# A change to a kernel

A Trainium2 kernel in raw Bass. Each change is traced through the code before it is run; then its result is given, and at the end why.

## The inputs

The reference program's inputs, by name, type and shape:

~~~text
x: float32 [16, 64, 256]
ctx_2048: float32 [16, 64, 256]
L0_xattn_w_in: float32 [192, 64]
L0_xattn_b_in: float32 [192]
L0_xattn_w_out: float32 [64, 64]
L0_xattn_b_out: float32 [64]
L0_xattn_w_ct: float32 [64, 64]
L0_xattn_b_ct: float32 [64]
L0_ffn_gate_w: float32 [8, 256]
L0_ffn_w1: float32 [8, 128, 256]
L0_ffn_w2: float32 [8, 256, 128]
L0_ffn_w3: float32 [8, 128, 256]
L0_ffn_ws1: float32 [128, 256]
L0_ffn_ws2: float32 [256, 128]
L0_ffn_ws3: float32 [128, 256]
~~~

## The kernel

This version passes the check below. Parts that the changes do not touch are left out, as marked.

~~~python
from contextlib import ExitStack
import concourse.bass as bass
from concourse import mybir
F32 = mybir.dt.float32
BF16 = mybir.dt.bfloat16
U32 = mybir.dt.uint32
ALU = mybir.AluOpType
ACT = mybir.ActivationFunctionType
P = 128
B, C, T = 16, 64, 256
PAIRS = B * C // P
HALVES = 4 * PAIRS
H, D = 8, 8
HG = 4
BAND = 64
W = P + BAND
NE, INTER = 8, 128
PARTS = 3
SPAN = PARTS * D
MROW = 96
EPS = 1e-5
NEG = -3.0e38
SLOTS = 5
LOADS = 3
TURNS = 2 * PARTS - 1
LOOP_LO, LOOP_HI = 2, PAIRS - 2
def experts_of(s):
    return [NE] if s == 0 else [2 * s - 2, 2 * s - 1]
class Link:
    def __init__(self, eng, sem):
        self.eng, self.sem, self.base, self.n = eng, sem, 0, 0
    def __call__(self, ins):
        self.n += 1
        ins.then_inc(self.sem, 1)
        return self.n
    def wait(self, n=None, wait_ge=None):
        (wait_ge or type(self.eng).wait_ge)(self.eng, self.sem, self.base + (n or self.n))
    def enter(self, i, per):
        self.start, self.per = self.base + self.n, per
        self.base, self.n = (i - LOOP_LO) * per + self.start, 0
    def leave(self):
        assert self.n == self.per, f"{self.n} links in an iteration"
        self.base, self.n = self.start + (LOOP_HI - LOOP_LO) * self.per, 0
HELD = {mybir.EngineType.SP: "sync", mybir.EngineType.Pool: "pool", mybir.EngineType.DVE: "vector", mybir.EngineType.PE: "tensor",
        mybir.EngineType.Activation: "scalar"}
def build(nc, x, ctx_in, w_qkT, b_qk, w_vT, b_v, w_oT, b_o, w_ct, b_ct, gate_wT, w1T, w3T, w2T, ws1T, ws3T, ws2T, out):
    with ExitStack() as st:
        def sb(name, shape, dt=F32):
            return st.enter_context(nc.sbuf_tensor(name, shape, dt))
        def ps(name, shape):
            return st.enter_context(nc.psum_tensor(name, shape, F32))
        def sem(name):
            return st.enter_context(nc.semaphore(name))
# ... lines 54 to 59 left out
        q_dram = nc.dram_tensor("q_parts", (2, PARTS, D * H, T), BF16, kind="Internal").ap()
        k_dram = nc.dram_tensor("k_parts", (2, TURNS, D * H, T), BF16, kind="Internal").ap()
        wqk = sb("wqk", [P, 2, P])
        bqk = sb("bqk", [P, 2])
        wv = sb("wv", [P, P])
        bv = sb("bv", [P, 2, P])
        wo = sb("wo", [P, 2, C])
        wct = sb("wct", [P, P])
        bct = sb("bct", [P, 1])
        gw = sb("gw", [P, 2, NE])
        w1 = sb("w1", [P, 2, (NE + 1) * INTER])
        w3 = sb("w3", [P, 2, (NE + 1) * INTER])
        w2 = sb("w2", [P, NE + 1, T])
# ... lines 73 to 83 left out
        qs = sb("qs", [P, 4, HG, T], BF16)
        ks = sb("ks", [P, 4, HG, T], BF16)
# ... lines 86 to 114 left out
        NAMES = """x_in ctx_in w_qk_in w_v_in w_o_in w_ct_in w_gate_in w_ffn_in parts_out row_in crow_in out_done
# ... lines 116 to 121 left out
        S = {n: sem(n) for n in NAMES}
        loaded = [sem(f"loaded{j}") for j in range(4)]
        def hold(eng, sem, value):
            eng.wait_ge(sem, value).then_inc(S["held_" + HELD[eng.engine]], 1)
        def wait(eng, s, r, value, alone=False):
            i, low = r
            if value(low) > 0:
                (hold if alone or eng.engine == mybir.EngineType.SP else type(eng).wait_ge)(eng, S[s] if isinstance(s, str) else s, value(i))
        def run(eng, body, link=None, per=0):
            for i in range(-1, LOOP_LO):
                body((i, i))
            with eng.Fori(LOOP_LO, LOOP_HI) as i:
                if link:
                    link.enter(i, per)
                body((i, LOOP_LO))
                if link:
                    link.leave()
            for i in range(LOOP_HI, PAIRS + 2):
                body((i, i))
        def has_half(k):
            return 0 <= k < HALVES
        def has_pair(p):
            return 0 <= p < PAIRS
        block = st.enter_context(nc.Block())
        @block.sync
        def _(sp):
            sp.dma_start(xin[:, :], x[0:P, :]).then_inc(S["x_in"], 16)
            sp.wait_ge(S["zeros_ready"], 2)
            for b in range(2):
                c = slice(C * b, C * b + C)
                for t in range(2):
                    sp.dma_start(wqk[c, t, c], w_qkT[:, C * t:C * t + C]).then_inc(S["w_qk_in"], 16)
                    sp.dma_start(bqk[c, t:t + 1], b_qk[C * t:C * t + C, :]).then_inc(S["w_qk_in"], 16)
            for b in range(2):
                c = slice(C * b, C * b + C)
                sp.dma_start(wv[c, c], w_vT).then_inc(S["w_v_in"], 16)
                for kt in range(2):
                    sp.dma_start(bv[:, kt, c], b_v.to_broadcast([P, C])).then_inc(S["w_v_in"], 16)
            def stacks(i, low, off):
                slot = off % 4
                b, hh = slot // 2, slot % 2
                pair = (i + off // 4, low + off // 4)
                wait(sp, "st_done", (i, low), lambda i: 4 * (4 * i + off - 4 + 1))
                wait(sp, "parts_out", pair, lambda p: 16 * 4 * (p + 1))
                if pair[1] == 0:
                    sp.wait_ge(S["zeros_ready"], 6)
                    sp.wait_ge(S["ks_ready"], 1)
                for dst, src, turn in ((qs, q_dram, 0), (ks, k_dram, D)):
                    v0 = src[b].rearrange("a (d h) t -> (a d) (h t)", h=H)[0:SPAN, HG * hh * T:HG * (hh + 1) * T]
                    three = bass.AP(tensor=v0.tensor, offset=v0.offset, ap=[[turn * H * T, PARTS], [H * T, SPAN], [1, HG * T]])
                    sp.dma_start(dst[0:PARTS * SPAN, slot, :, :].rearrange("r h t -> r (h t)"), three).then_inc(loaded[slot], 16)
                sp.dma_start(qs[MROW:MROW + PARTS, slot, :, :], zrows[:, :].rearrange("a (h t) -> a h t", h=HG)).then_inc(loaded[slot], 16)
            def body(r):
                i, low = r
                for j in range(4):
# ... lines 177 to 182 left out
                    if has_half(klow + 1):
                        off = j + 1
                        slot, par = off % 4, off % 2
                        wait(sp, "mt_ready", r, lambda i: 4 * i + off + 1)
                        dst = qs[MROW:MROW + PARTS, slot, :, :].rearrange("a h (q t) -> a (h q) t", q=2)
                        sp.dma_start(dst, mt[:, par, :]).then_inc(S["row_in"], 16)
                    if j == 1 and has_half(klow + 3):
                        stacks(i, low, j + 3)
                    if j == 2 and has_pair(low):
                        wait(sp, "x2_ready", r, lambda i: i)
                        sp.dma_start(ctx[:, :], ctx_in[bass.ds(i * P, P), :]).then_inc(S["ctx_in"], 16)
                        sp.dma_start(xres[:, :], x[bass.ds(i * P, P), :]).then_inc(S["ctx_in"], 16)
                    if j == 0 and has_pair(low + 1):
                        wait(sp, "parts_ready", r, lambda i: i + 2)
                        wait(sp, "dup_ready", r, lambda i: i + 2)
                        wait(sp, loaded[3], r, lambda i: 16 * LOADS * (i + 1))
                        for b in range(2):
                            for t, (dram, n) in enumerate(((q_dram, PARTS), (k_dram, TURNS))):
                                sp.dma_start(dram[b].rearrange("a r t -> r a t"),
                                             parts[C * b:C * b + C, t, 0:n, :]).then_inc(S["parts_out"], 16)
# ... lines 203 to 205 left out
                    if j == 3 and has_pair(low - 1):
                        wait(sp, "combt_ready", r, lambda i: i)
                        wait(sp, "cb_ready", r, lambda i: i - 1)
                        sp.dma_start(crow[:, :].rearrange("a (e t) -> a e t", e=NE), combT[:, :]).then_inc(S["crow_in"], 16)
            run(sp, body)
            sp.wait_ge(S["out_done"], 16 * PAIRS)
        @block.scalar
        def _(act):
            act.wait_ge(S["zeros_ready"], 4)
            for h in range(H):
                act.dma_start(wo[32 * (h % HG):32 * (h % HG) + D, h // HG, :], w_oT[D * h:D * h + D, :]).then_inc(S["w_o_in"], 16)
            act.dma_start(wo[D:D + 1, 0, :], b_o).then_inc(S["w_o_in"], 16)
            for b in range(2):
                c = slice(C * b, C * b + C)
                act.dma_start(wct[c, c], w_ct).then_inc(S["w_ct_in"], 16)
                act.dma_start(bct[c, :], b_ct).then_inc(S["w_ct_in"], 16)
            act.dma_start(gw[:, :, :], gate_wT.rearrange("(c p) e -> p c e", p=P)).then_inc(S["w_gate_in"], 16)
            for w_sb, big, shared in ((w1, w1T, ws1T), (w3, w3T, ws3T)):
                act.dma_start(w_sb[:, :, 0:NE * INTER], big.rearrange("(c p) e -> p c e", p=P)).then_inc(S["w_ffn_in"], 16)
                act.dma_start(w_sb[:, :, NE * INTER:], shared.rearrange("(c p) e -> p c e", p=P)).then_inc(S["w_ffn_in"], 16)
            act.dma_start(w2[:, 0:NE, :], w2T).then_inc(S["w_ffn_in"], 16)
            act.dma_start(w2[:, NE, :], ws2T).then_inc(S["w_ffn_in"], 16)
            def exp(r, j, n):
                i, low = r
                kt, g0 = n // 2, 2 * (n % 2)
                wait(act, "st_done", r, lambda i: 4 * (4 * i + j) + n + 1)
                if n == 0:
                    wait(act, "pv_done", r, lambda i: 4 * i + j - 1)
                act.activation(pt[:, j % 2, kt, g0:g0 + 2, :], st_ps[:, n % 2, 0:2 * W].rearrange("p (h w) -> p h w", h=2),
                               ACT.Exp, scale=float(D) ** -0.5).then_inc(S["exp_done"], 1)
            def max_rows(r, j):
                wait(act, "mt_done", r, lambda i: 4 * i + j + 2)
                if has_half(4 * r[1] + j):
                    wait(act, "st_done", r, lambda i: 4 * (4 * i + j) + 1)
                wait(act, "row_in", r, lambda i: 16 * (4 * i + j))
                act.copy(mt[:, (j + 1) % 2, :], st_ps[0:PARTS * 2 * HG, 0, 2 * W:]).then_inc(S["mt_ready"], 1)
            def tanh(r, o, s):
                n = len(experts_of(s)) * P
                wait(act, "up_done", r, lambda i: SLOTS * (i + o) + s + 1)
                wait(act, "hidden_ready", r, lambda i: SLOTS * (i + o) + s)
                act.activation(th[:, 0:n], h_ps[:, 0:n], ACT.Tanh, scale=0.5).then_inc(S["tanh_done"], 1)
            def body(r):
                i, low = r
                mid, tail, new = has_pair(low - 1), has_pair(low - 2), has_pair(low + 1)
                for j in range(4):
# ... lines 251 to 258 left out
                    if j == 0 and new:
                        wait(act, "qk_done", r, lambda i: i + 2)
                        wait(act, "parts_out", r, lambda i: 16 * 4 * (i + 1))
                        for t in range(2):
                            act.activation(parts[:, t, 0, :], m_ps[:, T * t:T * t + T], ACT.Identity,
                                           bias=bqk[:, t:t + 1]).then_inc(S["part1_ready"], 1)
                    if here:
                        exp(r, j, 1)
# ... lines 267 to 286 left out
                    if j == 2 and mid:
                        wait(act, "gt_done", r, lambda i: i)
                        act.copy(gT[:, :], m_ps[0:NE, 0:P]).then_inc(S["gt_ready"], 1)
                        tanh(r, -1, 0)
                    if j == 3 and mid:
                        tanh(r, -1, 2)
                        wait(act, "combt_done", r, lambda i: i)
                        wait(act, "crow_in", r, lambda i: 16 * (i - 1))
                        act.copy(combT[:, :], m_ps[0:NE, 0:P]).then_inc(S["combt_ready"], 1)
                    if here:
                        exp(r, j, 3)
# ... lines 298 to 301 left out
            run(act, body)
        @block.gpsimd
        def _(pool):
            link = Link(pool, S["pool_link"])
            link(pool.memset(mhalf[:, :], -0.5))
            link.wait()
            def constants():
                link(pool.memset(ks[:, :, :, :].rearrange("p a b c -> p (a b c)").bitcast(U32), 0))
                link(pool.memset(ident[:, :], 0.0))
                link(pool.memset(identb[:, :], 0.0))
                link(pool.memset(band[:, :, :], 0.0))
                link.wait()
                pool.memset(ks[MROW:MROW + PARTS, :, :, :], -1.0).then_inc(S["ks_ready"], 1)
                pool.wait_ge(S["ks_ready"], 1)
                for sign in (1, -1):
                    for t in range(2):
                        link(pool.affine_select(out=band[:, t, :], in_=band[:, t, :], compare_op=ALU.is_ge, fill=NEG,
                                                base=BAND + sign * (BAND - P) * t, pattern=[[sign, W]],
                                                channel_multiplier=-sign))
                    link.wait()
                for t in (ident, identb):
                    pool.affine_select(out=t[:, :], in_=t[:, :], compare_op=ALU.not_equal, fill=1.0, base=0,
                                       pattern=[[-1, P]], channel_multiplier=1).then_inc(S["ident_ready"], 1)
            def normalize(r, p, n, src, ve, nm, rs, dst, used):
                wait(pool, f"ve{n}_ready", r, lambda i: i + p + 1)
                pool.tensor_tensor(rs[:, :], ve[:, :], mhalf[:, :], ALU.pow).then_inc(S[f"rs{n}_ready"], 1)
                wait(pool, used, r, lambda i: i + p)
                wait(pool, f"rs{n}_ready", r, lambda i: i + p + 1, alone=True)
                pool.tensor_scalar(dst[:, :], src[:, :], nm[:, 0:1], rs[:, 0:1], ALU.add,
                                   ALU.mult).then_inc(S["xn_ready" if n == 1 else "xn2_ready"], 1)
            def band_cut(r, j, kt):
                wait(pool, "exp_done", r, lambda i: 4 * (4 * i + j) + 2 * kt + 2, alone=True)
                edge = BAND * (1 + kt)
                low_side = pt[:, j % 2, kt, :, 0:edge]
                high_side = pt[:, j % 2, kt, :, edge:W]
                pool.affine_select(out=low_side, in_=low_side, compare_op=ALU.is_ge, fill=0.0,
                                   base=BAND - BAND * kt, pattern=[[0, HG], [1, edge]],
                                   channel_multiplier=-1).then_inc(S["band_done"], 1)
                pool.affine_select(out=high_side, in_=high_side, compare_op=ALU.is_ge, fill=0.0,
                                   base=BAND + BAND * kt - edge, pattern=[[0, HG], [-1, W - edge]],
                                   channel_multiplier=1).then_inc(S["band_done"], 1)
            def spread(r, o):
                wait(pool, "gated_ready", r, lambda i: 4 * (i + o))
                wait(pool, "crow_in", r, lambda i: 16 * (i + o + 1), alone=True)
                pool.partition_broadcast(cb[:, :], crow[:, :], P).then_inc(S["cb_ready"], 1)
            def weigh(r, o, s):
                e0 = experts_of(s)[0]
                if s == 1:
                    wait(pool, "cb_ready", r, lambda i: i + o + 1)
                wait(pool, "hidden_ready", r, lambda i: SLOTS * (i + o) + s + 1)
                wait(pool, "down_done", r, lambda i: SLOTS * (i + o) + s - 1)
                pool.tensor_tensor(gwt[:, s % 2, :, :].rearrange("p e t -> p (e t)"), g[:, s % 2, :],
                                   cb[:, e0 * P:(e0 + 2) * P], ALU.mult).then_inc(S["gated_ready"], 1)
            def body(r):
                i, low = r
                mid, tail = has_pair(low - 1), has_pair(low - 2)
                for j in range(4):
                    here = has_half(4 * low + j)
                    if j == 0 and low == -1:
                        normalize(r, 1, 1, xin, ve1, nm1, rs1, xn, "v_done")
                        constants()
                    if j == 0 and tail:
                        weigh(r, -2, 1)
                    if j == 1 and tail:
                        weigh(r, -2, 3)
                    if here:
                        band_cut(r, j, 0)
                    if j == 0 and has_pair(low + 1):
                        wait(pool, "parts_out", r, lambda i: 16 * 4 * (i + 1))
                        wait(pool, "part2_ready", r, lambda i: i + 2)
                        pool.tensor_tensor(parts[:, :, 2, :], rest[:, :, :], parts[:, :, 1, :],
                                           ALU.subtract).then_inc(S["parts_ready"], 1)
                    if j == 0 and tail:
                        weigh(r, -2, 2)
                    if j == 1 and mid:
                        normalize(r, -1, 2, x2, ve2, nm2, rs2, xn2, "xt_done")
                    if j == 1 and tail:
                        weigh(r, -2, 4)
                    if j == 3 and has_pair(low + 2):
# ... lines 381 to 383 left out
                    if j == 3 and mid:
                        spread(r, -1)
            run(pool, body)
        @block.vector
        def _(dve):
            link = Link(dve, S["dve_link"])
            dve.memset(wqk[:, :, :], 0.0).then_inc(S["zeros_ready"], 1)
            dve.memset(wv[:, :], 0.0).then_inc(S["zeros_ready"], 1)
            dve.memset(wo[:, :, :], 0.0).then_inc(S["zeros_ready"], 1)
            dve.memset(wct[:, :], 0.0).then_inc(S["zeros_ready"], 1)
            dve.memset(zrows[:, :].bitcast(U32), 0).then_inc(S["zeros_ready"], 1)
            def norm_stats(src, stat, mv, ve, nm, ready):
                link(dve.bn_stats(stat[:, :], src[:, :]))
                link.wait(wait_ge=hold)
                link(dve.bn_aggr(mv[:, :], stat[:, :]))
                link.wait()
                dve.tensor_scalar(nm[:, :], mv[:, 0:1], -1.0, None, ALU.mult)
                dve.tensor_scalar(ve[:, :], mv[:, 1:2], EPS, None, ALU.add).then_inc(S[ready], 1)
            def row_max(r, j, n):
                qt = n // 2
                wait(dve, "s_done", r, lambda i: 4 * (4 * i + j + 2) + n + 1, alone=True)
                for hd in range(2):
                    col = 2 * (2 * (n % 2) + hd) + qt
                    ins = dve.tensor_tensor_reduce(masked[:, 2 * n + hd, :], s_ps[:, n % 2, W * hd:W * hd + W], band[:, qt, :], 1.0, NEG,
                                                   ALU.add, ALU.max, mx[:, j % 2, col:col + 1])
                ins.then_inc(S["max_done"], 1)
            def max_head(r, j):
                wait(dve, "mt_done", r, lambda i: 4 * i + j + 1)
                wait(dve, "max_done", r, lambda i: 4 * (4 * i + j + 3))
                dve.tensor_copy(mparts[:, j % 2, 0, :], mx[:, j % 2, :]).then_inc(S["head_ready"], 1)
            def max_part(r, j, step):
                q = j % 2
                if step == 0:
                    wait(dve, "mparts_ready", r, lambda i: 4 * i + j + 2)
                    wait(dve, "head_ready", r, lambda i: 4 * i + j + 3)
                    dve.tensor_tensor(mrest[:, :], mx[:, q, :], mparts[:, q, 0, :], ALU.subtract).then_inc(S["mrest_ready"], 1)
                if step == 1:
                    wait(dve, "mrest_ready", r, lambda i: 4 * i + j + 3)
                    dve.tensor_copy(mparts[:, q, 1, :], mrest[:, :]).then_inc(S["mid_ready"], 1)
                if step == 2:
                    wait(dve, "mid_ready", r, lambda i: 4 * i + j + 3)
                    dve.tensor_tensor(mparts[:, q, 2, :], mrest[:, :], mparts[:, q, 1, :], ALU.subtract).then_inc(S["mparts_ready"], 1)
            def divide_turn(r, b, p):
                wait(dve, "pv_done", r, lambda i: 4 * (i + p) + 2 * b + 2)
                dve.transpose(o1[:, :, :].rearrange("p a b -> p (a b)"), pv_ps[:, :]).then_inc(S["pv_read"], 1)
            def divide_recip(r, b, p):
                wait(dve, "pv_read", r, lambda i: 2 * (i + p) + b + 1)
                link(dve.reciprocal(rden[:, :], o1[:, :, D]))
            def divide(r, b, p):
                link(dve.tensor_tensor(o2[:, :, 0:D], o1[:, :, 0:D], rden[:, :].unsqueeze(2).to_broadcast([P, 16, D]), ALU.mult))
            def divide_back(r, b, p):
                wait(dve, "o_done", r, lambda i: i + p)
                dve.transpose(oT[:, b, :], o2[:, :, :].rearrange("p a b -> p (a b)")).then_inc(S["oT_ready"], 1)
            def hidden(r, o, s):
                n = len(experts_of(s)) * P
                wait(dve, "tanh_done", r, lambda i: SLOTS * (i + o) + s + 1)
                link(dve.scalar_tensor_tensor(out=u[:, 0:n], in0=th[:, 0:n], scalar=1.0, in1=h_ps[:, 0:n],
                                              op0=ALU.add, op1=ALU.mult))
                link.wait()
                if s == 0:
                    wait(dve, "down_done", r, lambda i: SLOTS * (i + o))
                    dst = gwt[:, 0, 0, :]
                else:
                    wait(dve, "gated_ready", r, lambda i: 4 * (i + o) + max(s - 2, 0))
                    dst = g[:, s % 2, 0:n]
                dve.scalar_tensor_tensor(out=dst, in0=u[:, 0:n], scalar=0.5, in1=h_ps[:, 2 * P:2 * P + n],
                                         op0=ALU.mult, op1=ALU.mult).then_inc(S["hidden_ready"], 1)
            def first_rest(r):
                wait(dve, "part1_ready", r, lambda i: 2 * (i + 2))
                wait(dve, "parts_ready", r, lambda i: i + 1)
                for t in range(2):
                    ins = dve.scalar_tensor_tensor(out=rest[:, t, :], in0=m_ps[:, T * t:T * t + T],
                                                   scalar=bqk[:, t:t + 1], in1=parts[:, t, 0, :],
                                                   op0=ALU.add, op1=ALU.subtract)
                ins.then_inc(S["rest_ready"], 1)
            def part_copies(r):
                wait(dve, "part2_ready", r, lambda i: i + 2)
                wait(dve, "parts_out", r, lambda i: 16 * 4 * (i + 1))
                dve.tensor_copy(parts[:, 1, PARTS:TURNS, :], parts[:, 1, 0:TURNS - PARTS, :]).then_inc(S["dup_ready"], 1)
            def next_v(r):
                if r[1] == -1:
                    dve.wait_ge(S["w_v_in"], 16 * 6)
                wait(dve, "v_done", r, lambda i: i + 2)
                wait(dve, "v_ready", r, lambda i: i + 1)
                dve.tensor_tensor(vnext[:, :, :].rearrange("p a d -> p (a d)"), m_ps[:, 0:2 * P],
                                  bv[:, :, :].rearrange("p a d -> p (a d)"), ALU.add).then_inc(S["vnext_ready"], 1)
            def gate(r):
                wait(dve, "ctx_in", r, lambda i: 32 * i)
                wait(dve, "ct_done", r, lambda i: i - 1)
                wait(dve, "o_done", r, lambda i: i)
                dve.scalar_tensor_tensor(out=y[:, :], in0=m_ps[:, 0:T], scalar=0.0, in1=ctx[:, :],
                                         op0=ALU.max, op1=ALU.mult).then_inc(S["y_ready"], 1)
            def residual(r):
                if r[1] == 1:
                    dve.wait_ge(S["w_ct_in"], 16 * 4)
                wait(dve, "x2k_ready", r, lambda i: i - 1)
                wait(dve, "xn2_ready", r, lambda i: i - 1)
                wait(dve, "ct_done", r, lambda i: i)
                dve.scalar_tensor_tensor(out=x2[:, :], in0=m_ps[:, 0:T], scalar=bct[:, 0:1], in1=xres[:, :],
                                         op0=ALU.add, op1=ALU.add).then_inc(S["x2_ready"], 1)
                wait(dve, "x2_ready", r, lambda i: i)
                norm_stats(x2, stat2, mv2, ve2, nm2, "ve2_ready")
            def result(r):
                wait(dve, "x2k_ready", r, lambda i: i - 1)
                wait(dve, "out_done", r, lambda i: 16 * (i - 2))
                wait(dve, "down_done", r, lambda i: SLOTS * (i - 1))
                dve.tensor_tensor(res[:, :], y_ps[:, 0:T], x2k[:, :], ALU.add).then_inc(S["res_ready"], 1)
            def body(r):
                i, low = r
                mid, tail, new = has_pair(low - 1), has_pair(low - 2), has_pair(low + 1)
                for j in range(4):
                    ahead = has_half(4 * low + j + 2)
                    b, p = {0: (1, -1), 3: (0, 0)}.get(j, (0, -99))
                    ends = has_pair(low + p)
                    if ahead:
                        row_max(r, j, 0)
                    if j == 0 and low == -1:
                        dve.wait_ge(S["x_in"], 16)
                        norm_stats(xin, stat1, mv1, ve1, nm1, "ve1_ready")
                        dve.memset(qs[:, :, :, :].rearrange("p a b c -> p (a b c)").bitcast(U32), 0).then_inc(S["zeros_ready"], 1)
                        dve.memset(v[:, :, :, :, :], 1.0).then_inc(S["consts_ready"], 1)
                        dve.memset(o2[:, :, :], 1.0).then_inc(S["consts_ready"], 1)
                        for e in range(NE):
                            dve.memset(iota8[:, e:e + 1], float(e)).then_inc(S["consts_ready"], 1)
                        dve.wait_ge(S["consts_ready"], 2 + NE)
                        dve.wait_ge(S["ident_ready"], 2)
                        dve.wait_ge(S["w_qk_in"], 16 * 8)
                    if j == 0 and ahead:
                        row_max(r, j, 1)
                    if j == 0 and new:
                        first_rest(r)
                    if j == 3 and mid:
                        wait(dve, "gexp_ready", r, lambda i: i)
# ... lines 517 to 576 left out
                    if j == 0 and new:
                        part_copies(r)
                    if ahead:
                        max_part(r, j, 2)
                    if j == 0 and tail:
                        hidden(r, -2, 3)
                    if j == 0 and new:
                        next_v(r)
                    if j == 1 and tail:
                        hidden(r, -2, 4)
                    if j == 2 and mid:
                        hidden(r, -1, 0)
                        wait(dve, "g_done", r, lambda i: i, alone=True)
                        link(dve.max(gtop[:, :], m_ps[:, 0:NE]))
                        link.wait()
                        dve.tensor_scalar(gdif[:, :], m_ps[:, 0:NE], gtop[:, 0:1], None,
                                          ALU.subtract).then_inc(S["gdif_ready"], 1)
                    if j == 3 and mid:
# ... lines 595 to 597 left out
        def _(pe):
            def scores(r, j, n):
                slot, qt, g0 = (j + 2) % 4, n // 2, 2 * (n % 2)
                if n == 0:
                    wait(pe, loaded[slot], r, lambda i: 16 * LOADS * (i + (j + 2) // 4 + 1))
                wait(pe, "max_done", r, lambda i: 4 * (4 * i + j + 2) + n - 1)
                for hd in range(2):
                    ins = pe.matmul(s_ps[:, n % 2, W * hd:W * hd + W], qs[:, slot, g0 + hd, P * qt:P * qt + P],
                                    ks[:, slot, g0 + hd, BAND * qt:BAND * qt + W], start=True, stop=True)
                ins.then_inc(S["s_done"], 1)
            def scores_t(r, j, n):
# ... lines 609 to 614 left out
                for hd in range(2):
                    ins = pe.matmul(st_ps[:, n % 2, W * hd:W * hd + W], ks[:, j, g0 + hd, P * kt:P * kt + P],
                                    qs[:, j, g0 + hd, BAND * kt:BAND * kt + W], start=True, stop=True)
                ins.then_inc(S["st_done"], 1)
            def turn_max(r, j):
                wait(pe, "exp_done", r, lambda i: 4 * (4 * i + j) - 1)
                wait(pe, "mt_ready", r, lambda i: 4 * i + j + 1)
                wait(pe, "mparts_ready", r, lambda i: 4 * i + j + 2)
                pe.matmul(st_ps[0:PARTS * 2 * HG, 0, 2 * W:], mparts[:, (j + 1) % 2, :, :].rearrange("p a b -> p (a b)"), identb[:, :],
                          start=True, stop=True).then_inc(S["mt_done"], 1)
            def probs_v(r, j, kt):
                slot = (j - 1) % 4
                b, hh = slot // 2, slot % 2
                wait(pe, "band_done", r, lambda i: 4 * (4 * i + j - 1) + 2 * kt + 2)
                if kt == 0:
                    wait(pe, "v_ready", r, lambda i: i + (j + 3) // 4)
                    if hh == 0:
                        wait(pe, "pv_read", r, lambda i: (4 * i + j - 1) // 2 if isinstance(i, int) else 2 * i + (j - 1) // 2)
                for gq in range(HG):
                    ins = pe.matmul(pv_ps[32 * gq:32 * gq + 32, T * hh + BAND * kt:T * hh + BAND * kt + W],
                                    v[:, kt, b, HG * hh + gq, :], pt[:, (j - 1) % 2, kt, gq, :],
                                    start=(kt == 0), stop=(kt == 1), skip_group_check=True)
                if kt == 1:
                    ins.then_inc(S["pv_done"], 1)
            def up(r, o, s):
                es = experts_of(s)
                wait(pe, "hidden_ready", r, lambda i: SLOTS * (i + o) + s)
                if s == 0:
                    wait(pe, "xt_ready", r, lambda i: i + o + 1)
                    if r[1] + o == 0:
                        pe.wait_ge(S["w_ffn_in"], 16 * 6)
                for t, w in enumerate((w1, w3)):
                    for n, e in enumerate(es):
                        c0 = (2 * t + n) * P
                        for c in range(2):
                            ins = pe.matmul(h_ps[:, c0:c0 + P], w[:, c, e * INTER:(e + 1) * INTER], xn2T[:, c, :],
                                            start=(c == 0), stop=(c == 1))
                ins.then_inc(S["up_done"], 1)
            def down(r, o, s):
# ... lines 654 to 659 left out
                for n, e in enumerate(es):
                    ins = pe.matmul(y_ps[:, 0:T], gwt[:, s % 2, n, :], w2[:, e, :],
                                    start=(s == 0), stop=(s == SLOTS - 1 and n == 1))
                ins.then_inc(S["down_done"], 1)
            def qk(r):
                wait(pe, "combt_ready", r, lambda i: i - 1)
                if r[1] == -1:
                    pe.wait_ge(S["w_qk_in"], 16 * 8)
                wait(pe, "xn_ready", r, lambda i: i + 2)
                for t in range(2):
                    ins = pe.matmul(m_ps[:, T * t:T * t + T], wqk[:, t, :], xn[:, :], start=True, stop=True)
                ins.then_inc(S["qk_done"], 1)
            def project_v(r):
                wait(pe, "part1_ready", r, lambda i: 2 * (i + 2))
                wait(pe, "rest_ready", r, lambda i: i + 2)
                if r[1] == -1:
                    pe.wait_ge(S["w_v_in"], 16 * 6)
                for kt in range(2):
                    ins = pe.matmul(m_ps[:, P * kt:P * kt + P], xn[:, P * kt:P * kt + P], wv[:, :], start=True, stop=True)
                ins.then_inc(S["v_done"], 1)
            def project_o(r):
                wait(pe, "vnext_ready", r, lambda i: min(i + 2, PAIRS) if isinstance(i, int) else i + 2)
                if r[1] == 1:
                    pe.wait_ge(S["w_o_in"], 16 * 9)
                wait(pe, "oT_ready", r, lambda i: 2 * i)
                for b in range(2):
                    for hh in range(2):
                        ins = pe.matmul(m_ps[C * b:C * b + C, 0:T], wo[:, hh, :], oT[:, b, T * hh:T * hh + T],
                                        start=(hh == 0), stop=(hh == 1))
                ins.then_inc(S["o_done"], 1)
            def project_ct(r):
                if r[1] == 1:
                    pe.wait_ge(S["w_ct_in"], 16 * 4)
                wait(pe, "y_ready", r, lambda i: i)
                pe.matmul(m_ps[:, 0:T], wct[:, :], y[:, :], start=True, stop=True).then_inc(S["ct_done"], 1)
            def turn_x(r):
                wait(pe, "x2_ready", r, lambda i: i)
                wait(pe, "xn2_ready", r, lambda i: i)
                for c in range(2):
                    ins = pe.transpose(m_ps[:, P * c:P * c + P], xn2[:, P * c:P * c + P], ident[:, :])
                ins.then_inc(S["xt_done"], 1)
            def logits(r):
                if r[1] == 1:
                    pe.wait_ge(S["w_gate_in"], 16)
                wait(pe, "xt_ready", r, lambda i: i)
                for c in range(2):
                    ins = pe.matmul(m_ps[0:NE, 0:P], gw[:, c, :], xn2T[:, c, :], start=(c == 0), stop=(c == 1))
                ins.then_inc(S["gt_done"], 1)
            def turn_logits(r):
                wait(pe, "gt_ready", r, lambda i: i, alone=True)
                pe.transpose(m_ps[:, 0:NE], gT[:, :], ident[0:NE, 0:NE]).then_inc(S["g_done"], 1)
            def turn_comb(r):
                wait(pe, "gdif_ready", r, lambda i: i)
                wait(pe, "comb_ready", r, lambda i: i)
                pe.transpose(m_ps[0:NE, 0:P], comb[:, :], ident[:, :]).then_inc(S["combt_done"], 1)
            def body(r):
                i, low = r
# ... lines 717 to 719 left out
                    def s(n):
                        if ahead:
                            scores(r, j, n)
                    def t(n):
                        if here:
                            scores_t(r, j, n)
                    def pv(*kts):
                        if back:
                            for kt in kts:
                                probs_v(r, j, kt)
# ... lines 730 to 791 left out
                        t(2)
                        s(3)
                        if mid:
                            up(r, -1, 2)
                            turn_comb(r)
                        t(3)
            pe.wait_ge(S["ident_ready"], 2)
            run(pe, body)
DVE_LINKS = 21
_IN = ["x", "ctx_in", "w_qkT", "b_qk", "w_vT", "b_v", "w_oT", "b_o", "w_ct", "b_ct", "gate_wT", "w1T", "w3T", "w2T",
       "ws1T", "ws3T", "ws2T"]
def kernel(x, ctx_2048, L0_xattn_w_in, L0_xattn_b_in, L0_xattn_w_out, L0_xattn_b_out, L0_xattn_w_ct, L0_xattn_b_ct,
           L0_ffn_gate_w, L0_ffn_w1, L0_ffn_w2, L0_ffn_w3, L0_ffn_ws1, L0_ffn_ws2, L0_ffn_ws3):
    import numpy as np
    import concourse.bacc as bacc
    from concourse.bass_utils import run_bass_kernel_spmd
    a = {k: np.asarray(t) for k, t in locals().items() if k not in ("np", "bacc", "run_bass_kernel_spmd")}
    w_in, b_in = a["L0_xattn_w_in"], a["L0_xattn_b_in"]
    w_qk = w_in[:2 * C].reshape(2, H, D, C).transpose(3, 0, 2, 1).reshape(C, 2 * C)
    b_qk = b_in[:2 * C].reshape(2, H, D).transpose(0, 2, 1).reshape(2 * C, 1)
    ins = {
        "x": a["x"].reshape(B * C, T), "ctx_in": a["ctx_2048"].reshape(B * C, T),
        "w_qkT": w_qk, "b_qk": b_qk,
        "w_vT": w_in[2 * C:].T, "b_v": b_in[2 * C:].reshape(1, C),
        "w_oT": a["L0_xattn_w_out"].T, "b_o": a["L0_xattn_b_out"].reshape(1, C),
        "w_ct": a["L0_xattn_w_ct"], "b_ct": a["L0_xattn_b_ct"].reshape(C, 1),
        "gate_wT": a["L0_ffn_gate_w"].T,
        "w1T": a["L0_ffn_w1"].transpose(2, 0, 1).reshape(T, NE * INTER),
        "w3T": a["L0_ffn_w3"].transpose(2, 0, 1).reshape(T, NE * INTER),
        "w2T": a["L0_ffn_w2"].transpose(2, 0, 1),
        "ws1T": a["L0_ffn_ws1"].T, "ws3T": a["L0_ffn_ws3"].T, "ws2T": a["L0_ffn_ws2"].T,
    }
    nc = bacc.Bacc("TRN2", target_bir_lowering=False, num_devices=1)
    arrays, args = {}, []
    for name in _IN:
        t = np.ascontiguousarray(ins[name])
        arrays[f"in_{name}"] = t
        args.append(nc.dram_tensor(f"in_{name}", t.shape, mybir.dt.from_np(t.dtype), kind="ExternalInput").ap())
    args.append(nc.dram_tensor("out_0", (B * C, T), F32, kind="ExternalOutput").ap())
    build(nc, *args)
    r = run_bass_kernel_spmd(nc, [arrays], core_ids=[0])
    return r.results[0]["out_0"].reshape(B, C, T)
~~~

## The check

Each version is built for the chip and then run in the instruction-level simulator with its race detector on. The run must end, and the outputs must be finite and agree with the reference within bounds. A version can fail by a data race, a semaphore race, a deadlock, NaN or inf, wrong values, a read of memory that it has not written, or a refusal by the build. The simulator fills memory that was never written with NaN and refuses most reads of bytes that still belong to an earlier tile. The race detector takes semaphore waits and drains, with what follows from them, as order. Queue order serves between TensorE's matmuls and transposes, except in the row-tile case below; on another engine it does not order a compute instruction's write after an earlier compute instruction's read, whatever the distance. It also counts as data races, when nothing orders them, two engines on one PSUM bank and 32-partition quadrant, reads included; two matmuls from different row tiles of one tiling mode into one bank and quadrant; and two Pool instructions in which different Q7 cores both read or both write the same 16 partitions, the cores being counted from each operand's start partition. A wait on an engine's compute instruction covers its earlier compute instructions. Most reads of SBUF or PSUM bytes last written under another tensor's name are refused, padding included.

## Change 1, to the kernel above

~~~diff
--- before.py
+++ after.py
@@ -43,7 +43,7 @@
         self.base, self.n = self.start + (LOOP_HI - LOOP_LO) * self.per, 0
 HELD = {mybir.EngineType.SP: "sync", mybir.EngineType.Pool: "pool", mybir.EngineType.DVE: "vector", mybir.EngineType.PE: "tensor",
         mybir.EngineType.Activation: "scalar"}
-def build(nc, x, ctx_in, w_qkT, b_qk, w_vT, b_v, w_oT, b_o, w_ct, b_ct, gate_wT, w1T, w3T, w2T, ws1T, ws3T, ws2T, out):
+def build(nc, x, ctx_in, w_qk, b_qk, w_v, b_v, w_o, w_ct, b_ct, w_gate, w_1, w_3, w_2, out):
     with ExitStack() as st:
         def sb(name, shape, dt=F32):
             return st.enter_context(nc.sbuf_tensor(name, shape, dt))
@@ -146,17 +146,18 @@
         @block.sync
         def _(sp):
             sp.dma_start(xin[:, :], x[0:P, :]).then_inc(S["x_in"], 16)
-            sp.wait_ge(S["zeros_ready"], 2)
-            for b in range(2):
-                c = slice(C * b, C * b + C)
-                for t in range(2):
-                    sp.dma_start(wqk[c, t, c], w_qkT[:, C * t:C * t + C]).then_inc(S["w_qk_in"], 16)
-                    sp.dma_start(bqk[c, t:t + 1], b_qk[C * t:C * t + C, :]).then_inc(S["w_qk_in"], 16)
-            for b in range(2):
-                c = slice(C * b, C * b + C)
-                sp.dma_start(wv[c, c], w_vT).then_inc(S["w_v_in"], 16)
-                for kt in range(2):
-                    sp.dma_start(bv[:, kt, c], b_v.to_broadcast([P, C])).then_inc(S["w_v_in"], 16)
+            sp.dma_start(wqk[:, :, :], w_qk).then_inc(S["w_qk_in"], 16)
+            sp.dma_start(bqk[:, :], b_qk).then_inc(S["w_qk_in"], 16)
+            sp.dma_start(wv[:, :], w_v).then_inc(S["w_v_in"], 16)
+            sp.dma_start(bv[:, :, :], b_v.to_broadcast([P, 2 * P])).then_inc(S["w_v_in"], 16)
+            sp.dma_start(w1[:, :, :], w_1.rearrange("(c p) e -> p c e", p=P)).then_inc(S["w_ffn_in"], 16)
+            def later_weights():
+                sp.dma_start(wo[:, :, :], w_o).then_inc(S["w_o_in"], 16)
+                sp.dma_start(wct[:, :], w_ct).then_inc(S["w_ct_in"], 16)
+                sp.dma_start(bct[:, :], b_ct).then_inc(S["w_ct_in"], 16)
+                sp.dma_start(gw[:, :, :], w_gate.rearrange("(c p) e -> p c e", p=P)).then_inc(S["w_gate_in"], 16)
+                sp.dma_start(w3[:, :, :], w_3.rearrange("(c p) e -> p c e", p=P)).then_inc(S["w_ffn_in"], 16)
+                sp.dma_start(w2[:, :, :], w_2).then_inc(S["w_ffn_in"], 16)
             def stacks(i, low, off):
                 slot = off % 4
                 b, hh = slot // 2, slot % 2
@@ -164,8 +165,8 @@
                 wait(sp, "st_done", (i, low), lambda i: 4 * (4 * i + off - 4 + 1))
                 wait(sp, "parts_out", pair, lambda p: 16 * 4 * (p + 1))
                 if pair[1] == 0:
-                    sp.wait_ge(S["zeros_ready"], 6)
-                    sp.wait_ge(S["ks_ready"], 1)
+                    sp.wait_ge(S["zeros_ready"], 2 + slot // 2)
+                    sp.wait_ge(S["ks_ready"], 1 + slot // 2)
                 for dst, src, turn in ((qs, q_dram, 0), (ks, k_dram, D)):
                     v0 = src[b].rearrange("a (d h) t -> (a d) (h t)", h=H)[0:SPAN, HG * hh * T:HG * (hh + 1) * T]
                     three = bass.AP(tensor=v0.tensor, offset=v0.offset, ap=[[turn * H * T, PARTS], [H * T, SPAN], [1, HG * T]])
@@ -188,6 +189,8 @@
                         sp.dma_start(dst, mt[:, par, :]).then_inc(S["row_in"], 16)
                     if j == 1 and has_half(klow + 3):
                         stacks(i, low, j + 3)
+                    if j == 2 and low == -1:
+                        later_weights()
                     if j == 2 and has_pair(low):
                         wait(sp, "x2_ready", r, lambda i: i)
                         sp.dma_start(ctx[:, :], ctx_in[bass.ds(i * P, P), :]).then_inc(S["ctx_in"], 16)
@@ -211,20 +214,6 @@
             sp.wait_ge(S["out_done"], 16 * PAIRS)
         @block.scalar
         def _(act):
-            act.wait_ge(S["zeros_ready"], 4)
-            for h in range(H):
-                act.dma_start(wo[32 * (h % HG):32 * (h % HG) + D, h // HG, :], w_oT[D * h:D * h + D, :]).then_inc(S["w_o_in"], 16)
-            act.dma_start(wo[D:D + 1, 0, :], b_o).then_inc(S["w_o_in"], 16)
-            for b in range(2):
-                c = slice(C * b, C * b + C)
-                act.dma_start(wct[c, c], w_ct).then_inc(S["w_ct_in"], 16)
-                act.dma_start(bct[c, :], b_ct).then_inc(S["w_ct_in"], 16)
-            act.dma_start(gw[:, :, :], gate_wT.rearrange("(c p) e -> p c e", p=P)).then_inc(S["w_gate_in"], 16)
-            for w_sb, big, shared in ((w1, w1T, ws1T), (w3, w3T, ws3T)):
-                act.dma_start(w_sb[:, :, 0:NE * INTER], big.rearrange("(c p) e -> p c e", p=P)).then_inc(S["w_ffn_in"], 16)
-                act.dma_start(w_sb[:, :, NE * INTER:], shared.rearrange("(c p) e -> p c e", p=P)).then_inc(S["w_ffn_in"], 16)
-            act.dma_start(w2[:, 0:NE, :], w2T).then_inc(S["w_ffn_in"], 16)
-            act.dma_start(w2[:, NE, :], ws2T).then_inc(S["w_ffn_in"], 16)
             def exp(r, j, n):
                 i, low = r
                 kt, g0 = n // 2, 2 * (n % 2)
@@ -305,14 +294,15 @@
             link = Link(pool, S["pool_link"])
             link(pool.memset(mhalf[:, :], -0.5))
             link.wait()
+            def zero_keys(half):
+                two = slice(2 * half, 2 * half + 2)
+                link(pool.memset(ks[:, two, :, :].rearrange("p a b c -> p (a b c)").bitcast(U32), 0))
+                return lambda: pool.memset(ks[MROW:MROW + PARTS, two, :, :], -1.0).then_inc(S["ks_ready"], 1)
             def constants():
-                link(pool.memset(ks[:, :, :, :].rearrange("p a b c -> p (a b c)").bitcast(U32), 0))
                 link(pool.memset(ident[:, :], 0.0))
                 link(pool.memset(identb[:, :], 0.0))
                 link(pool.memset(band[:, :, :], 0.0))
                 link.wait()
-                pool.memset(ks[MROW:MROW + PARTS, :, :, :], -1.0).then_inc(S["ks_ready"], 1)
-                pool.wait_ge(S["ks_ready"], 1)
                 for sign in (1, -1):
                     for t in range(2):
                         link(pool.affine_select(out=band[:, t, :], in_=band[:, t, :], compare_op=ALU.is_ge, fill=NEG,
@@ -358,8 +348,12 @@
                 for j in range(4):
                     here = has_half(4 * low + j)
                     if j == 0 and low == -1:
+                        minus = zero_keys(0)
                         normalize(r, 1, 1, xin, ve1, nm1, rs1, xn, "v_done")
                         constants()
+                        pool.wait_ge(S["ident_ready"], 2)
+                        minus()
+                        pool.wait_ge(S["ks_ready"], 1)
                     if j == 0 and tail:
                         weigh(r, -2, 1)
                     if j == 1 and tail:
@@ -371,6 +365,10 @@
                         wait(pool, "part2_ready", r, lambda i: i + 2)
                         pool.tensor_tensor(parts[:, :, 2, :], rest[:, :, :], parts[:, :, 1, :],
                                            ALU.subtract).then_inc(S["parts_ready"], 1)
+                    if j == 0 and low == -1:
+                        minus = zero_keys(1)
+                        link.wait()
+                        minus()
                     if j == 0 and tail:
                         weigh(r, -2, 2)
                     if j == 1 and mid:
@@ -387,11 +385,10 @@
         @block.vector
         def _(dve):
             link = Link(dve, S["dve_link"])
-            dve.memset(wqk[:, :, :], 0.0).then_inc(S["zeros_ready"], 1)
-            dve.memset(wv[:, :], 0.0).then_inc(S["zeros_ready"], 1)
-            dve.memset(wo[:, :, :], 0.0).then_inc(S["zeros_ready"], 1)
-            dve.memset(wct[:, :], 0.0).then_inc(S["zeros_ready"], 1)
             dve.memset(zrows[:, :].bitcast(U32), 0).then_inc(S["zeros_ready"], 1)
+            def zero_queries(half):
+                two = slice(2 * half, 2 * half + 2)
+                dve.memset(qs[:, two, :, :].rearrange("p a b c -> p (a b c)").bitcast(U32), 0).then_inc(S["zeros_ready"], 1)
             def norm_stats(src, stat, mv, ve, nm, ready):
                 link(dve.bn_stats(stat[:, :], src[:, :]))
                 link.wait(wait_ge=hold)
@@ -462,7 +459,7 @@
                 dve.tensor_copy(parts[:, 1, PARTS:TURNS, :], parts[:, 1, 0:TURNS - PARTS, :]).then_inc(S["dup_ready"], 1)
             def next_v(r):
                 if r[1] == -1:
-                    dve.wait_ge(S["w_v_in"], 16 * 6)
+                    dve.wait_ge(S["w_v_in"], 32)
                 wait(dve, "v_done", r, lambda i: i + 2)
                 wait(dve, "v_ready", r, lambda i: i + 1)
                 dve.tensor_tensor(vnext[:, :, :].rearrange("p a d -> p (a d)"), m_ps[:, 0:2 * P],
@@ -475,7 +472,7 @@
                                          op0=ALU.max, op1=ALU.mult).then_inc(S["y_ready"], 1)
             def residual(r):
                 if r[1] == 1:
-                    dve.wait_ge(S["w_ct_in"], 16 * 4)
+                    dve.wait_ge(S["w_ct_in"], 32)
                 wait(dve, "x2k_ready", r, lambda i: i - 1)
                 wait(dve, "xn2_ready", r, lambda i: i - 1)
                 wait(dve, "ct_done", r, lambda i: i)
@@ -498,16 +495,14 @@
                     if ahead:
                         row_max(r, j, 0)
                     if j == 0 and low == -1:
+                        zero_queries(0)
                         dve.wait_ge(S["x_in"], 16)
                         norm_stats(xin, stat1, mv1, ve1, nm1, "ve1_ready")
-                        dve.memset(qs[:, :, :, :].rearrange("p a b c -> p (a b c)").bitcast(U32), 0).then_inc(S["zeros_ready"], 1)
                         dve.memset(v[:, :, :, :, :], 1.0).then_inc(S["consts_ready"], 1)
                         dve.memset(o2[:, :, :], 1.0).then_inc(S["consts_ready"], 1)
                         for e in range(NE):
                             dve.memset(iota8[:, e:e + 1], float(e)).then_inc(S["consts_ready"], 1)
-                        dve.wait_ge(S["consts_ready"], 2 + NE)
-                        dve.wait_ge(S["ident_ready"], 2)
-                        dve.wait_ge(S["w_qk_in"], 16 * 8)
+                        dve.wait_ge(S["w_qk_in"], 32)
                     if j == 0 and ahead:
                         row_max(r, j, 1)
                     if j == 0 and new:
@@ -580,8 +575,13 @@
                         max_part(r, j, 2)
                     if j == 0 and tail:
                         hidden(r, -2, 3)
+                    if j == 0 and low == -1:
+                        dve.wait_ge(S["consts_ready"], 2 + NE)
                     if j == 0 and new:
                         next_v(r)
+                    if j == 0 and low == -1:
+                        zero_queries(1)
+                        dve.wait_ge(S["ident_ready"], 2)
                     if j == 1 and tail:
                         hidden(r, -2, 4)
                     if j == 2 and mid:
@@ -619,6 +619,8 @@
             def turn_max(r, j):
                 wait(pe, "exp_done", r, lambda i: 4 * (4 * i + j) - 1)
                 wait(pe, "mt_ready", r, lambda i: 4 * i + j + 1)
+                if r[1] == -1:
+                    pe.wait_ge(S["ident_ready"], 2)
                 wait(pe, "mparts_ready", r, lambda i: 4 * i + j + 2)
                 pe.matmul(st_ps[0:PARTS * 2 * HG, 0, 2 * W:], mparts[:, (j + 1) % 2, :, :].rearrange("p a b -> p (a b)"), identb[:, :],
                           start=True, stop=True).then_inc(S["mt_done"], 1)
@@ -642,7 +644,7 @@
                 if s == 0:
                     wait(pe, "xt_ready", r, lambda i: i + o + 1)
                     if r[1] + o == 0:
-                        pe.wait_ge(S["w_ffn_in"], 16 * 6)
+                        pe.wait_ge(S["w_ffn_in"], 48)
                 for t, w in enumerate((w1, w3)):
                     for n, e in enumerate(es):
                         c0 = (2 * t + n) * P
@@ -664,7 +666,7 @@
             def qk(r):
                 wait(pe, "combt_ready", r, lambda i: i - 1)
                 if r[1] == -1:
-                    pe.wait_ge(S["w_qk_in"], 16 * 8)
+                    pe.wait_ge(S["w_qk_in"], 32)
                 wait(pe, "xn_ready", r, lambda i: i + 2)
                 for t in range(2):
                     ins = pe.matmul(m_ps[:, T * t:T * t + T], wqk[:, t, :], xn[:, :], start=True, stop=True)
@@ -673,14 +675,14 @@
                 wait(pe, "part1_ready", r, lambda i: 2 * (i + 2))
                 wait(pe, "rest_ready", r, lambda i: i + 2)
                 if r[1] == -1:
-                    pe.wait_ge(S["w_v_in"], 16 * 6)
+                    pe.wait_ge(S["w_v_in"], 32)
                 for kt in range(2):
                     ins = pe.matmul(m_ps[:, P * kt:P * kt + P], xn[:, P * kt:P * kt + P], wv[:, :], start=True, stop=True)
                 ins.then_inc(S["v_done"], 1)
             def project_o(r):
                 wait(pe, "vnext_ready", r, lambda i: min(i + 2, PAIRS) if isinstance(i, int) else i + 2)
                 if r[1] == 1:
-                    pe.wait_ge(S["w_o_in"], 16 * 9)
+                    pe.wait_ge(S["w_o_in"], 16)
                 wait(pe, "oT_ready", r, lambda i: 2 * i)
                 for b in range(2):
                     for hh in range(2):
@@ -689,7 +691,7 @@
                 ins.then_inc(S["o_done"], 1)
             def project_ct(r):
                 if r[1] == 1:
-                    pe.wait_ge(S["w_ct_in"], 16 * 4)
+                    pe.wait_ge(S["w_ct_in"], 32)
                 wait(pe, "y_ready", r, lambda i: i)
                 pe.matmul(m_ps[:, 0:T], wct[:, :], y[:, :], start=True, stop=True).then_inc(S["ct_done"], 1)
             def turn_x(r):
@@ -795,11 +797,9 @@
                             up(r, -1, 2)
                             turn_comb(r)
                         t(3)
-            pe.wait_ge(S["ident_ready"], 2)
             run(pe, body)
 DVE_LINKS = 21
-_IN = ["x", "ctx_in", "w_qkT", "b_qk", "w_vT", "b_v", "w_oT", "b_o", "w_ct", "b_ct", "gate_wT", "w1T", "w3T", "w2T",
-       "ws1T", "ws3T", "ws2T"]
+_IN = ["x", "ctx_in", "w_qk", "b_qk", "w_v", "b_v", "w_o", "w_ct", "b_ct", "w_gate", "w_1", "w_3", "w_2"]
 def kernel(x, ctx_2048, L0_xattn_w_in, L0_xattn_b_in, L0_xattn_w_out, L0_xattn_b_out, L0_xattn_w_ct, L0_xattn_b_ct,
            L0_ffn_gate_w, L0_ffn_w1, L0_ffn_w2, L0_ffn_w3, L0_ffn_ws1, L0_ffn_ws2, L0_ffn_ws3):
     import numpy as np
@@ -807,19 +807,24 @@
     from concourse.bass_utils import run_bass_kernel_spmd
     a = {k: np.asarray(t) for k, t in locals().items() if k not in ("np", "bacc", "run_bass_kernel_spmd")}
     w_in, b_in = a["L0_xattn_w_in"], a["L0_xattn_b_in"]
-    w_qk = w_in[:2 * C].reshape(2, H, D, C).transpose(3, 0, 2, 1).reshape(C, 2 * C)
-    b_qk = b_in[:2 * C].reshape(2, H, D).transpose(0, 2, 1).reshape(2 * C, 1)
+    def twice(m):
+        z = np.zeros_like(m)
+        return np.block([[m, z], [z, m]])
+    q_k = w_in[:2 * C].reshape(2, H, D, C).transpose(0, 3, 2, 1).reshape(2, C, C)
+    b_qk = b_in[:2 * C].reshape(2, H, D).transpose(2, 1, 0).reshape(C, 2)
+    w_o = np.zeros((HG, 32, 2, C), w_in.dtype)
+    w_o[:, :D] = a["L0_xattn_w_out"].T.reshape(2, HG, D, C).transpose(1, 2, 0, 3)
+    w_o[0, D, 0] = a["L0_xattn_b_out"]
     ins = {
         "x": a["x"].reshape(B * C, T), "ctx_in": a["ctx_2048"].reshape(B * C, T),
-        "w_qkT": w_qk, "b_qk": b_qk,
-        "w_vT": w_in[2 * C:].T, "b_v": b_in[2 * C:].reshape(1, C),
-        "w_oT": a["L0_xattn_w_out"].T, "b_o": a["L0_xattn_b_out"].reshape(1, C),
-        "w_ct": a["L0_xattn_w_ct"], "b_ct": a["L0_xattn_b_ct"].reshape(C, 1),
-        "gate_wT": a["L0_ffn_gate_w"].T,
-        "w1T": a["L0_ffn_w1"].transpose(2, 0, 1).reshape(T, NE * INTER),
-        "w3T": a["L0_ffn_w3"].transpose(2, 0, 1).reshape(T, NE * INTER),
-        "w2T": a["L0_ffn_w2"].transpose(2, 0, 1),
-        "ws1T": a["L0_ffn_ws1"].T, "ws3T": a["L0_ffn_ws3"].T, "ws2T": a["L0_ffn_ws2"].T,
+        "w_qk": np.stack([twice(q_k[0]), twice(q_k[1])], axis=1), "b_qk": np.concatenate([b_qk, b_qk]),
+        "w_v": twice(w_in[2 * C:].T), "b_v": np.tile(b_in[2 * C:], 4).reshape(1, 2 * P),
+        "w_o": w_o.reshape(P, 2, C),
+        "w_ct": twice(a["L0_xattn_w_ct"]), "b_ct": np.tile(a["L0_xattn_b_ct"], 2).reshape(P, 1),
+        "w_gate": a["L0_ffn_gate_w"].T,
+        "w_1": np.concatenate([a["L0_ffn_w1"].transpose(2, 0, 1).reshape(T, NE * INTER), a["L0_ffn_ws1"].T], axis=1),
+        "w_3": np.concatenate([a["L0_ffn_w3"].transpose(2, 0, 1).reshape(T, NE * INTER), a["L0_ffn_ws3"].T], axis=1),
+        "w_2": np.concatenate([a["L0_ffn_w2"].transpose(2, 0, 1), a["L0_ffn_ws2"].T[:, None]], axis=1),
     }
     nc = bacc.Bacc("TRN2", target_bir_lowering=False, num_devices=1)
     arrays, args = {}, []
~~~

### Trace

1. Hunks in order.
- `build` takes host-packed weights.
- SP prologue: five whole-tile loads, with no `zeros_ready` wait; `later_weights` holds six more.
- `stacks`: waits become `zeros_ready` ≥ 2 + slot//2 and `ks_ready` ≥ 1 + slot//2.
- SP body: `later_weights()` at low = -1, j = 2.
- ACT: the weight DMAs and the `zeros_ready` 4 wait go.
- Pool: `ks` is zeroed and set to -1 per half; the `ks_ready` wait leaves `constants`.
- DVE: four weight memsets go; `qs` is zeroed per half; the `consts_ready` and `ident_ready` waits move later.
- Weight waits get new counts on DVE and PE.
- PE: the `ident_ready` wait moves into `turn_max`.
- Host: new layouts.

2. DMA counts.
- `w_qk_in`: `wqk`, `bqk` give 32; both waits are 32.
- `w_v_in`: `wv`, `bv` give 32; both waits are 32.
- `w_ffn_in`: `w1`, `w3`, `w2` give 48; `up` waits 48.
- `w_o_in`: 16. `w_ct_in`: 32. `w_gate_in`: 16.

Each wait is the full total, so no partial count can meet it. The ACT read of `bqk` follows `qk_done`, which follows PE's wait of 32. `down` is partly left out; `w2` is read after `up` on PE, which holds the wait of 48. The four tiles that lost their memsets are now written whole by one DMA each, so no byte is unwritten.

3. Host layouts.
- `q_k[t][c, d*H+h]` equals the old `w_qk[c, t*C + d*H + h]`; `twice` and `stack(axis=1)` give [128, 2, 128].
- `b_qk` is [d, h, t] reshaped to (64, 2), doubled to (128, 2).
- `w_o`: row `D*h+d` with h = hh*4+g reshapes to [hh, g, d, c], then [g, d, hh, c]. That is partition 32g+d, plane hh, as in the old loop. The bias lands at partition 8, plane 0.
- `b_v` tiled four times covers kt × b.
- `w_1`, `w_3` are (256, 1152). `w_2` is (128, 9, 256), from the old separate shapes.

The values agree with the old ones.

4. The `bv` load: does the shape fit? `sp.dma_start(bv[:, :, :], b_v.to_broadcast([P, 2 * P]))` has destination [128, 2, 128] and source [128, 256]. Both hold 32768 fp32 elements, and the destination row is 256 contiguous elements. The Trainium skill, "DMA: Bandwidth & Descriptors", allows a source that repeats. The Trainium skill does not say whether the builder accepts different ranks. This stays an open build risk.

5. `zeros_ready` on DVE. The `zrows` memset gives 1, `zero_queries(0)` gives 2, `zero_queries(1)` gives 3, all on one engine in program order. Slots 0 and 1 wait 2, which covers `qs[:, 0:2]` and `zrows`. Slots 2 and 3 wait 3. For pair 0, low = -1, j = 1 calls off = 4, so slot 0 and pair (0, 0). At low = 0, j = 1, off = 4 gives pair 1, with no such wait and none needed. The other `stacks` calls are left out. `zero_queries(1)` sits at low = -1, j = 0 after `next_v`, which needs `v_done` 1. `project_v` needs only `part1_ready`, `rest_ready` and `w_v_in`, none of which depends on `stacks`. No cycle forms.

6. Pool order at low = -1, j = 0: `mhalf` memset (link 1, waited), `ks[:, 0:2]` zero (link 2), `normalize`, three memsets (links 3 to 5), `link.wait()` for 5.
- The -1 write to `ks[96:99, 0:2]` comes after that wait, so it follows link 2.
- Neighbours of the zero memset: the `pow` waits on `ve1_ready` only, so it is unordered with link 2. Both write tiles starting at partition 0. The memset spans 128 partitions, and `rs` is taken to span the 128 rows of `xin`, so each core writes its own 16 partitions. The core rule is not met.
- The -1 memset starts at partition 96, so core 0 writes partitions 96 to 98, where other instructions use core 6. It must be ordered with every full-width Pool write on both sides.
- Before it: `pool.wait_ge(S["ident_ready"], 2)` covers the last `affine_select` and all earlier Pool work, including `xn`.
- After it: `pool.wait_ge(S["ks_ready"], 1)` orders the `parts[:, :, 2, :]` write.

7. Second half on Pool. The `parts` subtraction is followed by `zero_keys(1)`, link 10 (links 6 to 9 are the band selects). Both write from partition 0 over different tensors. `link.wait()` for 10 covers the subtraction and the zeroing, then `minus()` writes `ks[96:99, 2:4]` and raises `ks_ready` to 2. The two increments are ordered by the wait for 1.

No `pool.wait_ge(S["ks_ready"], 2)` follows. Is the next full-width Pool write ordered after this memset?
- At low = -1, `here`, `mid` and `tail` are false, so j = 1 and j = 2 print nothing.
- At j = 3, `has_pair(low + 2)` is true. Lines 381 to 383 are left out.
- `normalize` with n = 1 is printed only for low = -1, yet `qk` waits `xn_ready` ≥ i + 2. A further `xn` producer must therefore run before `qk` at i = 0, and its count needs `normalize(…)` with p = 2 in that iteration.
- Its `pow` writes `rs1` on all partitions after `ve1_ready` 2, with core 6 on partitions 96 to 111.

8. What does `ve1_ready` 2 follow? DVE computes those statistics later in iteration -1, in lines left out, after the second `xin` load on SP.
- DVE's own waits: `ident_ready` 2 precedes the second `minus()`. `row_max` at j = 2 waits `s_done` for half 0, which follows `loaded[0]`, hence `ks_ready` 1 only. At j = 3 half 1 uses slot 1, again `ks_ready` 1.
- SP: `ks_ready` 2 is first waited for slot 2. With off = j + 3 that is off = 6, at low = -1, j = 3. Slot 2 is first used by `scores` at low = 0, j = 0, after the normalize.
- The `xin` reload would carry the order only if SP issued it after the slot 2 `stacks`. No printed line shows that. Lines 177 to 182 and 203 to 205 are left out.

On the printed lines nothing orders the memset at partition 96 before the `rs1` write. The old code closed this pair with the wait for `ks_ready` inside `constants`, and the first half keeps such a wait.

9. Moved waits.
- `consts_ready` 10 now sits before `next_v`, and before later DVE writes to `o2` and reads of `iota8`.
- DVE reads `band` first in `row_max` at j = 2 (`ahead` needs -4 + j + 2 ≥ 0), after the moved `ident_ready` wait.
- PE reads `identb` first in `turn_max` at low = -1 (half 0 at j = 3), behind the new wait. The `ident` transposes start at low = 1. If the call were absent at low = -1, `mparts_ready` would still follow DVE's wait.

10. Weighing. Counts, layouts and the first-half `ks` setup close. The remaining fault is the second `minus()`: a Pool write from partition 96 with no wait after it, against the next full-width Pool write at j = 3. An unseen SP order could close it, and the `bv` rank mismatch could stop the build earlier, but neither is shown. The forecast is a data race under the Q7 core rule in iteration -1.

Verdict before the run: it fails with a data race (chance of passing: 42 in 100).

### Result

The version failed with a data race.

~~~text
RaceCondition: Serialization hazard (Pool instruction with Q7 core 0 writing SBUF partitions 96-111 then Pool instruction with Q7 core 6 writing SBUF partitions 96-111): the earlier instruction is Pool instruction #22 and engine Pool is only synchronized with Pool instructions through #21 when the current instruction issues; two Q7 cores both reading, or both writing, the same 16 SBUF partitions at the same time can corrupt data and hang the Pool engine (seen on trn2 hardware). Make the Pool engine wait for the earlier instruction's completion before it issues the current one.
Earlier instruction:
I-921 :  PL Memset wait:S[pool_link]>=10 out=[dt.bfloat16@ks_set+395264:[[4096, 3], [1, 2048]]] mode=Const constant=49024  update:S[ks_ready]++1
Current instruction:
I-923 :  PL TensorTensor wait:S[ve1_ready]>=2 out=[dt.float32@rs1_set:[[1, 128], [1, 1]]] in=[dt.float32@ve1_set:[[1, 128], [1, 1]], dt.float32@mhalf_set:[[1, 128], [1, 1]]] op=AluOpType.pow  update:S[rs1_ready]++1
~~~

## Trying a fix

Steps 7, 8 and 10 found it: #22 (I-921) is the second `minus()`, core 0 on partitions 96-111; I-923 is the `rs1` `pow`, core 6 there. Its `ve1_ready` 2 does not cover `ks_ready` 2. Pool must wait for that count.

~~~diff
--- before.py
+++ after.py
@@ -370,4 +370,5 @@
                         link.wait()
                         minus()
+                        pool.wait_ge(S["ks_ready"], 2)
                     if j == 0 and tail:
                         weigh(r, -2, 2)
~~~

The second memset raises `ks_ready` to exactly 2, so the new wait completes before Pool issues the `pow` or any later full-width write. Its inputs are already waited for and it depends on no later work, so no deadlock or new count arises. The first half already has the same guard. The risk is a second fault hidden in later iterations, likely one that rests on left-out lines around the moved `consts_ready` and `ident_ready` waits. Chance of passing: 84 in 100.

The patched version passed the check.

The run confirms that the added wait closes the reported pair and that no further fault shows; the patched version was not run on a chip. It cures the fault: Pool holds until the second `minus()` has completed. Given up is only the overlap of that memset with later Pool work. The same wait could stand at the start of `if j == 3 and has_pair(low + 2):`. The forecast's second fault was a guess at left-out lines, and none showed.

## Why change 1 failed

The deciding rule comes from the check and the message: two Q7 cores may not both write, or both read, the same 16 partitions unordered, even in different tensors, and the cores are counted from each operand's start partition. Before the change, `pool.wait_ge(S["ks_ready"], 1)` in `constants` protected the single -1 memset.

The message says that this can corrupt data and hang the Pool engine, and that it was seen on trn2 hardware. The Trainium skill, "GPSIMD Engine Reference", agrees that consecutive Pool instructions are no barrier between cores. By the message, harm on a chip is possible; neither version was run on one.

The trace in hindsight. Steps 7 and 8 decided it, and they hold: no wait follows the second `minus()`, and `ve1_ready` 2 does not carry its completion.

Step 7 inferred a `normalize` call in left-out lines from the `xn_ready` wait of `qk`; the message confirms it. Step 8 rested on unseen SP lines; the message shows that they gave no such order. Step 6 took `rs` as 128 rows, confirmed by `[[1, 128], [1, 1]]`. The `bv` doubt of step 4 is settled: the build accepted the load, and the patched version passed with it untouched.

To carry over. When a Pool instruction is moved or split into several, look for other Pool instructions in which a different core, counted from the operand's start partition, writes the same 16 partitions, or in which both read them, whatever tensor they touch. Check that waits, direct or through other engines, order each copy against those before it and those after it.
